# A change to a kernel

A Trainium2 kernel in raw Bass. Each change is traced through the code before it is run; then its result is given, and at the end why.

## The kernel

This version passes the check below. Parts that the changes do not touch are left out, as marked.

~~~python
from contextlib import ExitStack, contextmanager
from itertools import count
import concourse.bass as bass
from concourse import mybir
ALU = mybir.AluOpType
ACT = mybir.ActivationFunctionType
AX = mybir.AxisListType
F32 = mybir.dt.float32
P = 128
START = 1
BATCH = 8
T = 512
TOK = BATCH * T
SERIAL = count(1)
# ... lines 15 to 19 left out
class Signals:
    def __init__(self, nc, ctx):
        self.sets = [[ctx.enter_context(nc.semaphore(f"set{k}_{n}")) for n in range(SIGNALS)] for k in range(SETS)]
        self.ahead = [ctx.enter_context(nc.semaphore(f"ahead{n}")) for n in range(AHEAD)]
# ... lines 24 to 33 left out
    def set_back(self, eng):
        other = self.turn % SETS
        signals = self.sets[other][:self.used[other]]
# ... lines 37 to 56 left out
            def _(sp):
                POOLED[-1].set_back(sp)
# ... lines 59 to 64 left out
        loaded = POOLED[-1].ahead[POOLED[-1].loads]
# ... lines 66 to 68 left out
            def _(sp):
                load(sp, loaded, [(t[k][tuple([slice(None)] * len(tensors[k]))], src) for k, src in pairs])
        yield t, loaded, 16 * len(pairs)
class Chain:
    def __init__(self, eng, sem, i=0, per=0, before=0):
        self.eng, self.sem, self.base, self.per, self.n = eng, sem, i * per + before, per, 0
    def __call__(self, ins, signal=None, value=None):
        if signal is None:
            self.n += 1
            signal, value = self.sem, self.base + self.n
        ins.then_inc(signal, 1)
        self.eng.wait_ge(signal, START + value)
    def end(self):
        assert self.n == self.per, f"{self.n} steps of the chain in a pass, not {self.per}"
def load(queue, signal, pairs):
    for dst, src in pairs:
# ... lines 85 to 93 stand in the diff
        centered = dst if center else src
        LANES = BATCH // 2
        by_lane = lambda a: a.rearrange("p (r k) -> p k r", k=SPLIT)
# ... lines 97 to 102 stand in the diff
                for c in range(LANES):
                    pe.wait_ge(s["square_ready"], START + LANES * i + c + 1)
                    mm = pe.matmul(ps[32 * c:32 * c + 32, i, :], g["mean_mat"][:, 0:32], square[:, batch_cols(LANES * i + c)], start=True, stop=True)
                mm.then_inc(s["var_ready"], 1)
            for b in range(BATCH):
                if center:
                    pe.matmul(ps[:, b, :], g["center_mat"][:, :], src[:, batch_cols(b)], start=True, stop=True).then_inc(s["mean_ready"], 1)
# ... lines 110 to 121 left out
        def _(act):
            def deviations(i):
                act.wait_ge(s["sums_ready"], START + i + 1)
                act.activation(t["std"][:, i, :], t["var"][:, i, :], ACT.Sqrt, bias=eps_col).then_inc(s["std_ready"], 1)
            act.activation(t["warm"][:, :], g["eps"][:, 0:1], ACT.Sqrt)
            for b in range(BATCH):
                if center:
                    act.wait_ge(s["copied"], START + b + 1)
                act.activation(square[:, batch_cols(b)], centered[:, batch_cols(b)], ACT.Square).then_inc(s["square_ready"], 1)
                if b >= BATCH - 2:
                    deviations(b - BATCH + 2)
# ... lines 133 to 136 left out
                vec.tensor_tensor(t["own"][:, i, :], g["lanes"][:, :], ps[:, i, :], ALU.mult).then_inc(s["own_ready"], 1)
# ... lines 138 to 148 left out
                    vec.tensor_copy(dst[:, batch_cols(b)], ps[:, b, :]).then_inc(s["copied"], 1)
# ... lines 150 to 153 left out
                    vec.tensor_tensor(dst[:, cols], centered[:, cols], ps[:, 2 + b % 6, :], ALU.mult).then_inc(s["scaled"], 1)
# ... lines 155 to 173 left out
HD = 8
KT = T // P
BF16 = mybir.dt.bfloat16
LEVELS_Q = (0, 0, 1, 1, 0, 2)
LEVELS_K = (0, 1, 0, 1, 2, 0)
COMBOS = len(LEVELS_Q)
MAX_ROW = COMBOS * HD
CELL = 6 * HD
def after(b, per, k):
# ... lines 183 to 196 stand in the diff
        tensors |= {"bias": ([P, 3], F32), "wo": ([P, P], F32), "bo": ([P, 1], F32), "rows": ([P, 3, T], F32), "vturn": ([P, T], F32), "ctx": ([P, T], F32)}
        loads += [("bias", "L1a_bias"), ("wo", "L1a_wo"), ("bo", "L1a_bo")]
# ... lines 199 to 219 left out
    def order():
# ... lines 221 to 238 left out
        for item in LAST:
            yield item, (6, 7)
    place, fence, used, turn = {}, {}, {4: 0, 5: 0, 6: 0, 7: 0}, {4: 0, 5: 0, 6: 0, 7: 0}
    for item, banks in order():
        bank = min(banks, key=lambda k: turn[k])
# ... lines 244 to 250 stand in the diff
        parts_d, maxes_d, square_d = d["parts"], d["maxes"], d["square"]
# ... lines 252 to 254 left out
        def ready(eng, item):
            bank, k = place[item]
            eng.wait_ge(s[f"ready{bank}"], START + k + 1)
            return ps[:, bank, :]
        def taken(eng, item):
            bank, k = place[item]
            eng.wait_ge(s[f"taken{bank}"], START + k + 1)
        def taken_by(ins, item):
            ins.then_inc(s[f"taken{place[item][0]}"], 1)
# ... lines 264 to 270 stand in the diff
                    sp.dma_start(square_d[part].rearrange("(n d) (j m) -> (d j) n m", n=NH, m=32), t["rows"][:, part, :].rearrange("p (n m) -> p n m", n=NH)).then_inc(s["rows_written"], 16)
                sp.wait_ge(s["rows_written"], START + (b + 1) * 48)
                sp.wait_ge(s["lo_ready"], START + 2 * b)
                if b:
                    taken(sp, ("v", b - 1))
                for part, dst in enumerate((t["rest"][:, 0, :], t["rest"][:, 1, :], t["vturn"][:, :])):
                    sp.dma_start(dst, square_d[part]).then_inc(s["rows_back"], 16)
            def send(b):
                if b:
                    sp.wait_ge(s["first_stacked"], START + b * STACKED)
                    sp.wait_ge(s["second_stacked"], START + b * STACKED)
                sp.wait_ge(s["lo_ready"], START + 2 * b + 2)
                for part in range(2):
                    sp.dma_start(parts_d[part].rearrange("l p t -> p l t"), t["split"][:, :, part, :]).then_inc(s["written"], 16)
            def stack(b, half):
                signal = s["second_stacked"] if half else s["first_stacked"]
                pairs = slice(HALVES // 2 * half, HALVES // 2 * (half + 1))
# ... lines 288 to 294 stand in the diff
                            sp.dma_start(rows[64 * r + HD * c:64 * r + HD * (c + 1), b % 2, pairs, :], src[:, pairs, :]).then_inc(signal, 16)
            def put_maxima(b, k):
                sp.wait_ge(s["maxes_split"], START + 2 * b + k + 1)
                sp.dma_start(maxes_d[GH * k:GH * (k + 1)], t["maxsplit"][:, k, :, :]).then_inc(s["max_written"], 16)
                sp.wait_ge(s["max_written"], START + (2 * b + k + 1) * 16)
                for r in range(2):
                    src = maxes_d[GH * k:GH * (k + 1)].rearrange("(n r) l t -> r l n t", r=2)[r]
                    sp.dma_start(t["qs"][64 * r + MAX_ROW:64 * r + ROWS, b % 2, GH // 2 * k:GH // 2 * (k + 1), :], src).then_inc(s["max_stacked"], 16)
# ... lines 303 to 332 left out
                turn_context(BATCH - 1)
# ... lines 334 to 344 stand in the diff
                pool.wait_ge(s["written"], START + b * 32)
                for part in range(2):
                    rest, split = t["rest"][:, part, :], t["split"]
                    if not l1:
                        taken(pool, ("part", b, part))
                    own(pool.tensor_copy(split[:, 0, part, :], rest))
                    own(pool.tensor_tensor(rest, rest, split[:, 0, part, :], ALU.subtract))
                    own(pool.tensor_copy(split[:, 1, part, :], rest))
                    own(pool.tensor_tensor(split[:, 2, part, :], rest, split[:, 1, part, :], ALU.subtract), s["lo_ready"], 2 * b + part + 1)
            def split_maxima(b, k):
                taken(pool, ("turn", b, k))
                pool.wait_ge(s["max_written"], START + max(2 * b + k - 1, 0) * 16)
                row, split = t["maxrow"][:, k, :], t["maxsplit"][:, k, :, :]
# ... lines 358 to 360 left out
                own(pool.tensor_tensor(split[:, 2, :], row, split[:, 1, :], ALU.subtract), s["maxes_split"], 2 * b + k + 1)
# ... lines 362 to 369 left out
                    split_maxima(b + 1, 0)
# ... lines 371 to 377 stand in the diff
                what, b = item[:2]
                out = ps[:, bank, :]
                tokens = h[:, b * T:(b + 1) * T]
                if what == "max":
                    n, qt = item[2:]
                    if n == 0 and qt == 0:
                        pe.wait_ge(s["first_stacked"], START + (b + 1) * STACKED)
# ... lines 385 to 391 stand in the diff
                        for qt in range(KT):
                            taken(pe, ("max", b, n, qt))
                    for qt in range(KT):
                        mm = pe.transpose(out[0:GH, qt * P:(qt + 1) * P], t["negmax"][:, qt, GH * k:GH * (k + 1)], g["ident"][:, :])
                elif what == "part":
                    mm = pe.matmul(out, t["w"][:, item[2], :], tokens, start=True, stop=True)
                elif what == "v":
                    if l1:
                        pe.wait_ge(s["rows_back"], START + (b + 1) * 48)
# ... lines 401 to 414 left out
            def scores(b, u, pair):
                four, kt = divmod(u, KT)
                step = b * NH + u
                if step:
# ... lines 419 to 425 stand in the diff
                cell, bank = four % 2, 4 + four // 2
# ... lines 427 to 431 left out
                    pe.wait_ge(s[f"taken{spare}"], START + fence[b, spare])
# ... lines 433 to 439 stand in the diff
                side(item)
# ... lines 441 to 445 left out
            for b in range(BATCH):
                for u in range(NH):
                    step = b * NH + u
                    if u % GH == 0:
                        pe.wait_ge(s["max_stacked"], START + (2 * b + u // GH + 1) * 32)
# ... lines 451 to 465 left out
        def _(act):
# ... lines 467 to 483 left out
            for b in range(BATCH):
                for u in range(NH):
# ... lines 486 to 495 left out
                    if u == GH + 1:
                        act.wait_ge(s["pv_done"], START + b * NH + GH)
                        if b:
                            ready(act, ("ctx", b - 1))
                        act.activation(t["o"][:, 0, :], ps[:, 4, :], ACT.Copy).then_inc(s["o_copied"], 1)
# ... lines 501 to 507 stand in the diff
                    n, qt = item[2:]
                    out = ready(vec, item)
                    if qt == 0 and n % GH == 0 and b:
                        ready(vec, ("turn", b - 1, n // GH))
                    taken_by(vec.tensor_reduce(t["negmax"][:, qt, n:n + 1], out, AX.X, ALU.max, negate=True), item)
# ... lines 513 to 519 stand in the diff
                if l1:
                    vec.wait_ge(s["ctx_written"], START + b * 16)
# ... lines 522 to 557 left out
            copy_second(BATCH - 1)
            share_first(BATCH - 1)
# ... lines 560 to 573 stand in the diff
               "kvc": ([32, 2, T], F32), "kvsq": ([32, T], F32), "qc": ([64, T], F32), "mean32": ([32, P], F32)}
    loads = [("sel", "sel")] + [(a, "L3a_" + a) for a in ("wkv", "gkv", "wq", "wkdec", "wqdec", "wvdec", "wkrope", "wqrope", "wo", "cos", "sin", "masks")]
# ... lines 576 to 625 left out
        bank = bank_of(item)
        place[item] = (bank, used[bank])
        used[bank] += 1
    signals = ("loaded pool_ready ready6 ready7 taken6 taken7 squared rooted scaled rope_made nope_written rope_written0 rope_written1 first_stacked second_stacked max_written "
               "max_stacked turned_ready exp_ready pv_done o_copied pool vec")
    with stage(nc, "L3a", tensors, signals) as (block, t, s):
        h, x, ps = g["h"], g["x"], g["ps"]
# ... lines 633 to 646 left out
        def _(sp):
            load(sp, s["loaded"], [(t[a][tuple(slice(None) for _ in tensors[a][0])], w[b]) for a, b in loads])
# ... lines 649 to 660 left out
            def stack(b, half):
                signal = s["second_stacked"] if half else s["first_stacked"]
                pairs = slice(HALVES // 2 * half, HALVES // 2 * (half + 1))
                if b > 1:
                    sp.wait_ge(s["turned_ready"], START + (b - 2) * NH * KT + NH * KT // 2 * (half + 1))
# ... lines 666 to 672 stand in the diff
                        for ab in range(2):
                            src = rope_d[1 - part, half, ab].rearrange("(m n r) t -> r m n t", r=2, n=HALVES // 2)[r]
                            at = 64 * r + NOPE + ROPE // 2 * ab
                            sp.dma_start(rows[at:at + ROPE // 2, b % 2, pairs, :], src).then_inc(signal, 16)
            def put_maxima(b, k):
                taken(sp, ("turn", b, k))
                sp.dma_start(row_d[GH * k:GH * (k + 1)], t["maxrow"][:, k, :]).then_inc(s["max_written"], 16)
                sp.wait_ge(s["max_written"], START + (2 * b + k + 1) * 16)
                for r in range(2):
                    src = row_d[GH * k:GH * (k + 1)].rearrange("(o n r) t -> r o n t", r=2, o=1)[r]
# ... lines 683 to 700 left out
        def _(pool):
# ... lines 702 to 713 stand in the diff
                    for ab in range(2):
                        taken(pool, ("rope", b, part, half, ab))
                    pool.wait_ge(s[f"rope_written{k % 2}"], START + (2 * b + k // 2) * 16)
                    prod = t["prod"][:, k % 2, :, :]
                    pool.tensor_tensor(t["rope"][:, k % 2, 0, :], prod[:, 0, :], prod[:, 3, :], ALU.subtract).then_inc(s["rope_made"], 1)
                    pool.tensor_tensor(t["rope"][:, k % 2, 1, :], prod[:, 2, :], prod[:, 1, :], ALU.add).then_inc(s["rope_made"], 1)
        @block.tensor
        def _(pe):
            pe.wait_ge(s["loaded"], START + LOADED)
            pe.wait_ge(s["pool_ready"], START + 1)
# ... lines 724 to 727 left out
            def side(item):
# ... lines 729 to 733 left out
                if what == "max":
                    n, qt = item[2:]
# ... lines 736 to 742 stand in the diff
                    for r in range(2):
                        taken(pe, ("max", b, GH * k + GH - 2 + r, KT - 1))
                    for qt in range(KT):
                        mm = pe.transpose(out[0:GH, qt * P:(qt + 1) * P], t["negmax"][:, qt, GH * k:GH * (k + 1)], g["ident"][:, :])
# ... lines 747 to 778 left out
            def scores(b, u, pair):
                four, kt = divmod(u, KT)
                step = b * NH + u
                if step:
# ... lines 783 to 789 stand in the diff
            def values(b, u):
                four, kt = divmod(u, KT)
                cell, bank = four % 2, 4 + four // 2
# ... lines 793 to 795 left out
                    pe.wait_ge(s["o_copied"], START + max(2 * b - 1 + u // (2 * KT), 0))
# ... lines 797 to 803 stand in the diff
                side(item)
# ... lines 805 to 809 left out
            for b in range(BATCH):
                for u in range(NH):
                    if u % GH == 0:
                        pe.wait_ge(s["max_stacked"], START + (2 * b + u // GH + 1) * 32)
# ... lines 814 to 826 left out
        def _(act):
# ... lines 828 to 849 left out
            for b in range(BATCH):
                for u in range(NH):
                    kt = u % KT
# ... lines 853 to 865 left out
        def _(vec):
# ... lines 867 to 869 left out
            def maxima(b, i):
                for item in pair_of_maxima(b, i):
                    n, qt = item[2:]
# ... lines 873 to 875 left out
                    taken_by(vec.tensor_reduce(t["negmax"][:, qt, n:n + 1], out[:, 0:(qt + 1) * P], AX.X, ALU.max, negate=True), item)
            def take(item):
# ... lines 878 to 886 left out
                if what == "rms":
# ... lines 888 to 891 left out
                    vec.scalar_tensor_tensor(out=kvc, in0=kvc, scalar=t["gkv"][:, 0:1], in1=t["kvsq"][:, :], op0=ALU.mult, op1=ALU.mult).then_inc(s["scaled"], 1)
# ... lines 893 to 899 left out
                    taken_by(vec.tensor_tensor(prod[:, 1, :], t["sin"][:, :], out, ALU.mult), item)
# ... lines 901 to 907 stand in the diff
                    if b:
# ... lines 909 to 940 left out
SUB = 32
CHUNK = 2 * SUB
# ... lines 943 to 945 left out
def memory(nc, g, w):
    compact = ([P, BATCH, SUB], F32)
    tensors = {"ww": ([P, P], F32), "wr": ([P, P], F32), "tables": ([P, 11, SUB], F32), "cols": ([P, 4], F32), "scalars": ([P, 6], F32), "rowsel": ([P, SUB], F32), "rowpick": ([P, P], F32),
# ... lines 949 to 954 left out
    with stage(nc, "l0a", tensors, names) as (block, t, s):
        h, x, ps = g["h"], g["x"], g["ps"]
# ... lines 957 to 960 left out
        spread = lambda a: a.rearrange("p (o m) -> p o m", o=1).broadcast_to([P, BATCH, SUB])
# ... lines 962 to 967 left out
        def _(sp):
            load(sp, s["loaded"], [(t["ww"][:, :], w["L0a_ww"]), (t["wr"][:, :], w["L0a_wr"]), (t["tables"][:, :, :], w["L0a_tables"]), (t["cols"][:, :], w["L0a_cols"]),
                                   (t["rowsel"][:, :], w["L0a_rowsel"]), (t["rowpick"][:, :], w["L0a_rowpick"])])
        @block.gpsimd
        def _(pool):
# ... lines 973 to 981 left out
            def keys_of_state(k):
                c, ahead = k
                at = lambda shift, n: bass.ds(c * CHUNK + (ahead * CHUNK + shift), n)
# ... lines 985 to 992 left out
                pool.tensor_tensor(t["KT"][:, :, :], t["kt"][:, :, at(0, CHUNK)], tail, ALU.mult).then_inc(s["keys_ready"], 1)
# ... lines 994 to 1131 left out
                own(vec.tensor_tensor(t["masks"][:, n, :], table(power), table(mask), ALU.mult))
            own(vec.tensor_scalar(t["masks"][:, 0:2, :], t["masks"][:, 0:2, :], -1.0, None, ALU.mult), s["tables_ready"], 1)
# ... lines 1134 to 1151 left out
                        own(vec.tensor_tensor(out, gram(0), spread(t["masks"][:, n, :]), ALU.mult))
# ... lines 1153 to 1157 left out
                        own(vec.tensor_tensor(t["I"][:, a, :, :], gram(1), spread(t["masks"][:, 2, :]), ALU.mult))
# ... lines 1159 to 1209 left out
    tensors = {"in_w": ([P, 4 * P], F32), "in_b": ([P, 4], F32), "conv_w": ([P, 2, 4], F32), "conv_b": ([P, 2], F32),
               "c_w": ([P, 2, 16], F32), "D": ([P, 2], F32), "out_w": ([P, 2, P], F32), "out_b": ([P, 1], F32),
               "sixteenth": ([16, P], F32), "padded": ([P, 2, T + 3], F32), "silu_z": ([P, 2, T], F32), "conv": ([P, 2, T], F32),
               "xc": ([P, 2, T], F32), "c": ([16, T], F32), "gate": ([P, T], F32), "y": ([P, 2, T], F32), "res": ([P, T], F32)}
    with stage(nc, "l0b", tensors, "loaded pads_set sixteenth_set in_ready xi_ready z_ready conv_done xc_ready c_ready c_copied mean_ready gate_ready y_ready out_ready res_ready vec done") as (block, t, s):
        h, xn, x, ps = g["h"], g["xn"], g["x"], g["ps"]
        @block.sync
        def _(sp):
            load(sp, s["loaded"], [(t["in_w"][:, :], w["L0b_in_w"]), (t["in_b"][:, :], w["L0b_in_b"]), (t["conv_w"][:, :, :], w["L0b_conv_w"]),
                                   (t["conv_b"][:, :], w["L0b_conv_b"]), (t["c_w"][:, :, :], w["L0b_c_w"]), (t["D"][:, :], w["L0b_D"]),
                                   (t["out_w"][:, :, :], w["L0b_out_w"]), (t["out_b"][:, :], w["L0b_out_b"])])
        LOADED = 16 * 8
        @block.gpsimd
        def _(pool):
            pool.memset(t["padded"][:, :, 0:3], 0.0).then_inc(s["pads_set"], 1)
            pool.memset(t["sixteenth"][:, :], 1.0 / 16).then_inc(s["sixteenth_set"], 1)
# ... lines 1226 to 1294 left out
    tensors = {"w": ([P, 4 * P], F32), "bias": ([P, 4], F32), "q": ([P, 2, T], F32), "k": ([P, 2, T], F32), "v": ([P, 2, T], F32),
               "gate": ([P, 2, T], F32), "kv": ([P, T], F32), "sum": ([P, T], F32), "qg": ([P, T], F32), "one": ([P, T], F32)}
    with stage(nc, "l1b", tensors, "loaded ones_set products_ready parts_ready vec parts_used") as (block, t, s):
        h, x, ps = g["h"], g["x"], g["ps"]
        @block.sync
        def _(sp):
            load(sp, s["loaded"], [(t["w"][:, :], w["L1b_w"]), (t["bias"][:, :], w["L1b_bias"])])
        @block.gpsimd
        def _(pool):
            pool.memset(t["one"][:, :], 1.0).then_inc(s["ones_set"], 1)
        @block.tensor
        def _(pe):
            pe.wait_ge(s["loaded"], START + 32)
            with pe.Fori(0, BATCH // 2) as pair:
                for o in range(2):
                    pe.wait_ge(s["parts_ready"], START + pair * 8)
                    for e in range(4):
                        pe.matmul(ps[:, 4 * o + e, :], t["w"][:, e * P:(e + 1) * P], h[:, batch_cols(pair * 2 + o)], start=True, stop=True).then_inc(s["products_ready"], 1)
        @block.scalar
        def _(act):
            act.wait_ge(s["loaded"], START + 32)
            with act.Fori(0, BATCH // 2) as pair:
                for o in range(2):
                    act.wait_ge(s["parts_used"], START + pair * 2)
                    for e, (part, func) in enumerate((("q", ACT.Identity), ("k", ACT.Identity), ("v", ACT.Identity), ("gate", ACT.Sigmoid))):
                        act.wait_ge(s["products_ready"], START + pair * 8 + 4 * o + e + 1)
                        act.activation(t[part][:, o, :], ps[:, 4 * o + e, :], func, bias=t["bias"][:, e:e + 1]).then_inc(s["parts_ready"], 1)
# ... lines 1322 to 1336 left out
PAIRS = LOCAL_HEADS // 2
# ... lines 1338 to 1342 left out
    tensors = {"wqk": ([P, 8, P], F32), "wv": ([P, T], F32), "wo": ([P, PAIRS, P], F32), "scales": ([P, 4], F32), "raw": ([P, 4, T], F32), "tables": ([P, 2, 2, 2, T], F32), "rowsel": ([P, 32], F32),
               "headsel": ([P, 2, PAIRS], F32), "rowpick": ([P, 2, P], F32), "band": ([P, 2, T], F32), "bandb": ([P, 2, T], BF16), "identb": ([P, P], BF16), "hs": ([P, 2, T], F32),
               "sq": ([P, 4, 2, T], F32), "prod": ([P, 4, T], F32), "rope": ([P, 4, 2, T], F32), "rows": ([P, T], F32), "q_inverse": ([P, 2, UNITS, PAIRS], F32), "qk": ([P, 2, 8, T], F32),
               "v": ([P, 2, 4, T], F32), "vs": ([P, 2, 4, T], F32), "negmax": ([P, LAG + 1, 4], F32), "biases": ([P, LAG + 1, 4], F32), "sum": ([P, LAG + 1, 4], F32), "inverse": ([P, LAG + 1, 4], F32),
               "probs": ([P, LAG + 1, 4, P], F32), "turned": ([P, 2, T], F32), "o": ([P, PAIRS, T], F32)}
# ... lines 1348 to 1378 left out
        bank = bank_of(item)
# ... lines 1380 to 1382 left out
        h, ps = g["h"], g["ps"]
# ... lines 1384 to 1614 left out
                    vec.tensor_scalar(t["rows"][:, :], t["rows"][:, :], 1e-12, None, ALU.max).then_inc(s["rows_floored"], 1)
# ... lines 1616 to 1651 left out
                vec.tensor_reduce(t["negmax"][:, U % (LAG + 1), :], ps[:, U % 2, :].rearrange("p (m c) -> p m c", m=4), AX.X, ALU.max, negate=True).then_inc(s["found"], 1)
# ... lines 1653 to 1671 left out
FF_TILES = 3
# ... lines 1673 to 1676 left out
        def _(act):
            act.activation(dst[0:half, :], g["h"][0:half, :], ACT.Copy)
        @block.vector
        def _(vec):
            now = dst[:, :].rearrange("p (b t) -> p b t", t=T)
            before = g["h"][:, :].rearrange("p (b t) -> p b t", t=T)
            vec.memset(now[half:P, :, 0:1], 0.0)
            vec.tensor_copy(now[half:P, :, 1:T], before[half:P, :, 0:T - 1])
def gated_feed_forward(nc, g, w, layer):
    tensors = {"w1": ([P, 6, P], F32), "b1": ([P, 6], F32), "w2": ([P, 3, P], F32), "b2": ([P, 1], F32), "gelu": ([P, 2, FF_TILES, T], F32)}
    with stage(nc, f"l3f{layer}", tensors, "loaded up_ready gelu_ready gated_ready down_ready added") as (block, t, s):
        f, h, ps = g["xn"], g["h"], g["ps"]
        @block.sync
        def _(sp):
            load(sp, s["loaded"], [((t[a][:, :] if a[0] == "b" else t[a][:, :, :]), w[f"L3f{layer}_{a}"]) for a in ("w1", "b1", "w2", "b2")])
        @block.tensor
        def _(pe):
            pe.wait_ge(s["loaded"], START + 64)
            with pe.Fori(0, BATCH) as b:
                for e in range(6):
                    pe.wait_ge(s["gated_ready"], START + b * 3)
                    pe.matmul(ps[:, e, :], t["w1"][:, e, :], f[:, batch_cols(b)], start=True, stop=True).then_inc(s["up_ready"], 1)
                pe.wait_ge(s["added"], START + b)
                for e in range(3):
                    pe.wait_ge(s["gated_ready"], START + b * 3 + e + 1)
                    mm = pe.matmul(ps[:, 6, :], t["w2"][:, e, :], t["gelu"][:, 0, e, :], start=(e == 0), stop=(e == 2))
                mm.then_inc(s["down_ready"], 1)
        @block.scalar
        def _(act):
            act.wait_ge(s["loaded"], START + 64)
            with act.Fori(0, BATCH) as b:
                act.wait_ge(s["down_ready"], START + b)
                for e in range(3):
                    act.wait_ge(s["up_ready"], START + b * 6 + 2 * e + 2)
                    act.activation(t["gelu"][:, 0, e, :], ps[:, 2 * e + 1, :], ACT.Gelu, bias=t["b1"][:, 2 * e + 1:2 * e + 2]).then_inc(s["gelu_ready"], 1)
        @block.vector
        def _(vec):
            vec.wait_ge(s["loaded"], START + 64)
            with vec.Fori(0, BATCH) as b:
                for e in range(3):
                    vec.wait_ge(s["gelu_ready"], START + b * 3 + e + 1)
                    vec.scalar_tensor_tensor(out=t["gelu"][:, 0, e, :], in0=ps[:, 2 * e, :], scalar=t["b1"][:, 2 * e:2 * e + 1], in1=t["gelu"][:, 0, e, :],
                                             op0=ALU.add, op1=ALU.mult).then_inc(s["gated_ready"], 1)
                vec.wait_ge(s["down_ready"], START + b + 1)
                vec.scalar_tensor_tensor(out=h[:, batch_cols(b)], in0=ps[:, 6, :], scalar=t["b2"][:, 0:1], in1=h[:, batch_cols(b)], op0=ALU.add, op1=ALU.add).then_inc(s["added"], 1)
# ... lines 1722 to 1724 left out
        def _(vec):
            vec.tensor_tensor(g["x"][:, :], g["x"][:, :], g["h"][:, :], ALU.add)
# ... lines 1727 to 1731 left out
    tensors = {"in_w": ([P, 4 * P], F32), "conv_w": ([P, 2, 4], F32), "conv_b": ([P, 2], F32), "x_w": ([P, 2, P], F32), "w_dt": ([P, 2], F32), "b_dt": ([P, 2], F32),
               "A": ([P, 2, STATES], F32), "D": ([P, 2], F32), "out_w": ([P, 2, P], F32), "pick": ([P, 2 * STATES + 1, P], F32), "taps": ([P, 2, 4, P], F32),
               "padded": ([P, 2, T + 3], F32), "silu_z": double, "xc": double, "rows": ([P, T], F32), "rest": ([P, T], F32), "parts": ([P, 2, T], BF16), "pickb": ([P, 2 * STATES, P], BF16),
               "dt": double, "e": tile, "log": tile, "series": tile, "du": double, "B": ([P, 2, T], F32), "decay": double, "Bx": double, "state": tile, "hc": double}
# ... lines 1736 to 1755 left out
        bank = 6 + item[2] % 2 if item[0] in ("in", "conv") else 7 if item[0] == "u" else 6
# ... lines 1757 to 1759 left out
        h, xn, x, ps = g["h"], g["xn"], g["x"], g["ps"]
# ... lines 1761 to 1773 left out
        def _(sp):
            load(sp, s["loaded"], [((t[a][:, :] if n == 2 else t[a][:, :, :]), w["L2b_" + a]) for a, n in loads])
# ... lines 1776 to 1931 left out
                    own(vec.tensor_tensor(rest[0:PARTS, :], t["rows"][0:PARTS, :], parts[0:PARTS, :], ALU.subtract))
# ... lines 1933 to 1995 left out
EXPERTS = 8
# ... lines 1997 to 2012 left out
    tensors = {"w": ([P, EXPERTS], F32), "bias": (grid, F32), "logits": (grid, F32), "order": (grid, F32), "hot": (grid, F32), "hot2": (grid, F32), "a": (grid, F32),
               "top": (flat, F32), "top2": (flat, F32), "rank": (flat, F32), "sum": (flat, F32), "share": (grid, F32),
               "parts": ([P, TILES, 3, EXPERTS], BF16), "identb": ([P, P], BF16)}
# ... lines 2016 to 2019 left out
        def _(sp):
            load(sp, s["loaded"], [(t["w"][:, :], w[name + "_w"]), (t["bias"][:, :, :], w[name + "_bias"]), (t["order"][:, :, :], w["order"])])
        @block.gpsimd
        def _(pool):
            for half in route:
                pool.memset(half[:, :], 0.0).then_inc(s["route_cleared"], 1)
            pool.tensor_copy(t["identb"][:, :], g["ident"][:, :]).then_inc(s["route_cleared"], 1)
# ... lines 2027 to 2039 left out
        def _(act):
            act.wait_ge(s["exp_wanted"], START + 1)
            act.activation(t["a"][:, :, :], t["a"][:, :, :], ACT.Exp).then_inc(s["exp_ready"], 1)
            act.wait_ge(s["route_cleared"], START + len(route) + 1)
            for n in range(BATCH):
                act.wait_ge(s["turned"], START + n + 1)
                for half in route:
                    act.activation(half[0:3 * EXPERTS, n * T:(n + 1) * T], ps[0:3 * EXPERTS, n, :], ACT.Copy)
# ... lines 2048 to 2118 left out
        def _(sp):
            load(sp, s["loaded"], [(whole(t[a]), w[b]) for a, b in loads])
            sp.wait_ge(g["sent"], SENT)
            for k in range(LOADS):
                sp.dma_start(t["slots"][:, k * PER:(k + 1) * PER, :, :].rearrange("p n k d -> p n (k d)"), sent_d[k * PER * BLOCK:(k + 1) * PER * BLOCK].rearrange("(n p k) d -> p n (k d)", p=P, k=2)).then_inc(s[f"slots{k}"], 16)
            sp.wait_ge(g["returned"], RETURNED)
            for k in range(BATCH):
                sp.dma_start(t["done"][:, 4 * k:4 * k + 4, :], done_d[k * T:(k + 1) * T].rearrange("(n p) d -> p n d", p=P)).then_inc(s[f"done{k}"], 16)
# ... lines 2127 to 2382 left out
        def _(pool):
            pool.wait_ge(loaded, LOADED)
            pool.tensor_copy(t["pickb"][:, :, :], t["pick"][:, :, :]).then_inc(s["pick_ready"], 1)
# ... lines 2386 to 2401 left out
        def _(vec):
            with vec.Fori(0, BATCH) as b:
                for e in range(EXPERTS):
                    vec.wait_ge(s["route_ready"], START + b * EXPERTS + e + 1)
                    vec.wait_ge(s["used"], START + (b * 7 + e - 1 if e >= 2 else b * 7))
                    vec.tensor_tensor(t["weighted"][:, e % 2, :], h[:, batch_cols(b)], ps[:, e % 2, :], ALU.mult).then_inc(s["weighted"], 1)
                vec.wait_ge(s["out_ready"], START + b + 1)
                vec.tensor_tensor(x[:, batch_cols(b)], x[:, batch_cols(b)], ps[:, 4, :], ALU.add).then_inc(s["added"], 1)
def two_way_scan(nc, g, w):
# ... lines 2411 to 2418 left out
    with stage(nc, "l3b", tensors, names) as (block, t, s):
# ... lines 2420 to 2428 left out
        def _(sp):
            load(sp, s["loaded"], [((t[a][:, :] if n == 2 else t[a][:, :, :] if n == 3 else t[a][:, :, :, :]), w["L3b_" + a]) for a, n in loads])
        @block.gpsimd
        def _(pool):
            pool.memset(t["padded"][:, :, :], 0.0).then_inc(s["pool_ready"], 1)
            pool.memset(t["one"][:, :], 1.0).then_inc(s["pool_ready"], 1)
            pool.memset(t["mean"][:, :], 1.0 / (2 * P)).then_inc(s["pool_ready"], 1)
            pool.memset(t["xpad"][:, :, :, :], 0.0).then_inc(s["pool_ready"], 1)
# ... lines 2437 to 2493 left out
        def _(act):
# ... lines 2495 to 2497 left out
            with act.Fori(0, BATCH) as b:
# ... lines 2499 to 2522 left out
                for i in range(8):
# ... lines 2524 to 2526 left out
                    for st in tiles(d):
                        lo, hi = beyond(d, st)
                        sign, bias = (1.0, t["ncols"][:, st, i:i + 1]) if d == 0 else (-1.0, t["cols"][:, st, i:i + 1])
# ... lines 2530 to 2599 left out
def scratch(nc):
    shapes = {"parts": ([2, 3, P, T], BF16), "maxes": ([HEADS, 3, T], BF16), "square": ([4, P, T], F32), "rope": ([2, 2, 2, P, T], F32), "nope": ([2, P, T], F32), "row": ([HEADS, T], F32), "sent": ([SLOTS + TOK, ROW], F32), "done": ([TOK + SLOTS, P], F32)}
    return {k: nc.dram_tensor("scratch_" + k, shape, dt, kind="Internal").ap() for k, (shape, dt) in shapes.items()}
def program(nc, w, out, stages):
    w = w | {"scratch": scratch(nc)}
    with ExitStack() as ctx:
# ... lines 2606 to 2615 left out
            def _(sp):
                x_loaded = load(sp, s["x_loaded"], [(g["x"][:, :], w["x"]), (g["lanes"][:, :], w["lanes"]), (g["from_lane"][:, :, :], w["from_lane"]), (g["center_mat"][:, :], w["center_mat"])])
                sp.wait_ge(s["blank_ready"], START + 1)
                for k in range(BLOCKS):
                    sp.dma_start(w["scratch"]["sent"][k * BLOCK:(k + 1) * BLOCK].rearrange("(p k) d -> p (k d)", p=P), g["blank"][:, :]).then_inc(g["blank_sent"], 16)
                for k in range(TOK // BLOCK):
                    sp.dma_start(w["scratch"]["done"][k * BLOCK:(k + 1) * BLOCK].rearrange("(p k) d -> p (k d)", p=P), g["blank"][:, 0:2 * P]).then_inc(g["blank_sent"], 16)
                sp.wait_ge(s["x_loaded"], START + x_loaded)
            @block.gpsimd
            def _(pool):
                pool.memset(g["blank"][:, :], 0.0).then_inc(s["blank_ready"], 1)
                pool.memset(g["mean_mat"][:, :], 1.0 / P)
                pool.memset(g["eps"][:, 0:1], 1e-5)
                pool.memset(g["eps"][:, 1:2], 1e-6)
                pool.memset(g["ident"][:, :], 1.0).then_inc(s["zeroed"], 1)
                pool.wait_ge(s["zeroed"], START + 1)
                pool.affine_select(out=g["ident"][:, :], in_=g["ident"][:, :], compare_op=ALU.is_equal, fill=0.0, base=0, pattern=[[-1, P]], channel_multiplier=1)
        for run in stages:
            run(nc, g, w)
        with stage(nc, "end", {}, "x_stored") as (block, t, s):
            @block.sync
            def _(sp):
# ... lines 2638 to 2645 stand in the diff
def stage_l0b(nc, g, w):
    norm(nc, g, w)
    with nc.sbuf_tensor(f"xn{next(SERIAL)}", [P, TOK], F32) as xn:
        g["xn"] = xn
        normalize(nc, "l0b_norm", g, g["h"], xn, g["eps"][:, 0:1], weight=w["L0b_norm_w"], bias=w["L0b_norm_b"])
# ... lines 2651 to 2659 left out
def stage_l2f(nc, g, w):
    with linear_weights(nc, w, "L2e") as weights:
        norm(nc, g, w)
        with nc.sbuf_tensor(f"route{next(SERIAL)}", [P, TOK], BF16) as route_parts, nc.sbuf_tensor(f"route{next(SERIAL)}", [P, TOK], F32) as route_rows:
            route = (route_parts, route_rows)
# ... lines 2665 to 2678 stand in the diff
def stage_l2b(nc, g, w):
    norm(nc, g, w)
    with nc.sbuf_tensor(f"xn{next(SERIAL)}", [P, TOK], F32) as xn:
        g["xn"] = xn
        normalize(nc, "l2b_norm", g, g["h"], xn, g["eps"][:, 1:2], center=False, weight=w["L2b_norm_w"])
# ... lines 2684 to 2687 left out
def stage_l3f(nc, g, w):
    norm(nc, g, w)
    for layer in range(2):
        local_attention(nc, g, w, layer)
        with nc.sbuf_tensor(f"xn{next(SERIAL)}", [P, TOK], F32) as xn:
# ... lines 2693 to 2699 left out
def layout(inp):
# ... lines 2701 to 2767 left out
    first = (i // 2 == j // 2) & (i < j)
# ... lines 2769 to 2809 left out
    spread = lambda a: np.tile(a.T, (4, 1))
# ... lines 2811 to 2851 left out
~~~

## The check

Each version is built for the chip and then run in the instruction-level simulator with its race detector on. The run must end, and the outputs must be finite and agree with the reference within bounds. A version can fail by a data race, a semaphore race, a deadlock, NaN or inf, wrong values, a read of memory that it has not written, or a refusal by the build. The simulator fills memory that was never written with NaN and refuses most reads of bytes that still belong to an earlier tile.

## Change 1, to the kernel above

~~~diff
--- before.py
+++ after.py
@@ -85,9 +85,9 @@
         queue.dma_start(dst, src).then_inc(signal, 16)
     return 16 * len(pairs)
 SPLIT = 16
-def normalize(nc, name, g, src, dst, eps_col, center=True, weight=None, bias=None):
+def normalize(nc, name, g, src, dst, eps_col, center=True, weight=None, bias=None, meanwhile=None):
     tensors = {"square": ([P, TOK], F32), "wb": ([P, 2], F32), "warm": ([P, 1], F32), "own": ([P, 2, T], F32), "var": ([P, 2, SPLIT], F32), "std": ([P, 2, SPLIT], F32), "inverse": ([P, 2, T], F32)}
-    signals = "wb_loaded mean_ready copied square_ready var_ready own_ready sums_ready std_ready inverse_ready spread scaled"
+    signals = "wb_loaded mean_ready copied square_ready var_ready own_ready sums_ready std_ready inverse_ready spread scaled set"
     with stage(nc, name, tensors, signals) as (block, t, s):
         ps, square = g["ps"], t["square"]
         loads = [(t["wb"][:, k:k + 1], x) for k, x in enumerate((weight, bias)) if x is not None]
@@ -97,6 +97,10 @@
         @block.sync
         def _(sp):
             load(sp, s["wb_loaded"], loads)
+        @block.gpsimd
+        def _(pool):
+            if meanwhile is not None:
+                meanwhile(Chain(pool, s["set"]))
         @block.tensor
         def _(pe):
             def variances(i):
@@ -183,14 +187,14 @@
     return b * per + k if k > 0 else b * per
 NH = HEADS
 GH = NH // 2
-def paired_attention(nc, g, w, kind, d):
+def paired_attention(nc, g, w, kind, d, ks, vaug):
     l1 = kind == "L1a"
     scale = {"L1a": 8 ** -0.5, "L2a": P ** -0.5}[kind]
     PARTS = 3 if l1 else 2
     HALVES = NH // 2
     ROWS = MAX_ROW + 3
-    tensors = {"split": ([P, 3, 2, T], BF16), "rest": ([P, 2, T], F32), "qs": ([P, 2, HALVES, T], BF16), "ks": ([P, 2, HALVES, T], BF16), "negmax": ([P, KT, NH], F32),
-               "maxrow": ([GH, 2, T], F32), "maxsplit": ([GH, 2, 3, T], BF16), "vaug": ([P, 2, KT, NH * CELL], F32), "pt": ([P, 2, KT, T], F32), "o": ([P, 2, T], F32),
+    tensors = {"split": ([P, 3, 2, T], BF16), "rest": ([P, 2, T], F32), "qs": ([P, 2, HALVES, T], BF16), "negmax": ([P, KT, NH], F32),
+               "maxrow": ([GH, 2, T], F32), "maxsplit": ([GH, 2, 3, T], BF16), "pt": ([P, 2, KT, T], F32), "o": ([P, 2, T], F32),
                "sel": ([P, 4, P], F32), "sums": ([P, T], F32), "w": ([P, 3, P], F32)}
     loads = [("sel", "sel"), ("w", kind + "_w")]
     if l1:
@@ -244,7 +248,7 @@
         turn[bank] = len(place) + 1
         place[item] = (bank, used[bank])
         used[bank] += 1
-    signals = ("loaded pool_ready ready4 ready5 ready6 ready7 taken4 taken5 taken6 taken7 hi_ready lo_ready written first_stacked second_stacked rows_written rows_back maxes_split max_written "
+    signals = ("loaded ready4 ready5 ready6 ready7 taken4 taken5 taken6 taken7 hi_ready lo_ready written first_stacked second_stacked rows_written rows_back maxes_split max_written "
                "max_stacked turned_ready exp_ready pv_done o_copied ctx_written ctx_back added pool vec")
     with stage(nc, kind, tensors, signals) as (block, t, s):
         h, x, ps = g["h"], g["x"], g["ps"]
@@ -264,7 +268,6 @@
         @block.sync
         def _(sp):
             load(sp, s["loaded"], [((t[a][:, :] if len(tensors[a][0]) == 2 else t[a][:, :, :]), w[b]) for a, b in loads])
-            sp.wait_ge(s["pool_ready"], START + 1)
             def shuffle(b):
                 for part in range(3):
                     taken(sp, ("part", b, part))
@@ -288,7 +291,7 @@
                 if b > 1:
                     sp.wait_ge(s["turned_ready"], START + (b - 2) * NH * KT + NH * KT // 2 * (half + 1))
                 sp.wait_ge(s["written"], START + b * 32 + 32)
-                for part, (rows, levels) in enumerate(((t["qs"], LEVELS_Q), (t["ks"], LEVELS_K))):
+                for part, (rows, levels) in enumerate(((t["qs"], LEVELS_Q), (ks, LEVELS_K))):
                     for c, level in enumerate(levels):
                         for r in range(2):
                             src = parts_d[part, level].rearrange("(n r d) t -> r d n t", r=2, d=HD)[r]
@@ -334,11 +337,6 @@
         @block.gpsimd
         def _(pool):
             own = Chain(pool, s["pool"])
-            for r in range(2):
-                own(pool.memset(t["ks"][64 * r + 32:64 * r + 64, :, :, :], 1.0))
-            own(pool.memset(t["vaug"][:, :, :, :], 0.0))
-            cells = t["vaug"][:, :, :, :].rearrange("p e kt (n c) -> p (e kt) n c", c=CELL)
-            own(pool.memset(cells[:, :, :, 3 * HD:4 * HD], 1.0), s["pool_ready"], 1)
             def split_parts(b):
                 if l1:
                     pool.wait_ge(s["rows_back"], START + (b + 1) * 48)
@@ -371,7 +369,6 @@
         @block.tensor
         def _(pe):
             pe.wait_ge(s["loaded"], START + LOADED)
-            pe.wait_ge(s["pool_ready"], START + 1)
             def side(item):
                 bank, k = place[item]
                 pe.wait_ge(s[f"taken{bank}"], START + k)
@@ -385,7 +382,7 @@
                     if n == GH and qt == 0:
                         pe.wait_ge(s["second_stacked"], START + (b + 1) * STACKED)
                     rows = row_tile(n % 2, MAX_ROW)
-                    mm = pe.matmul(out, t["qs"][rows, b % 2, n // 2, qt * P:(qt + 1) * P], t["ks"][rows, b % 2, n // 2, :], start=True, stop=True)
+                    mm = pe.matmul(out, t["qs"][rows, b % 2, n // 2, qt * P:(qt + 1) * P], ks[rows, b % 2, n // 2, :], start=True, stop=True)
                 elif what == "turn":
                     k = item[2]
                     for n in range(GH * k + GH - 2, GH * k + GH):
@@ -419,7 +416,7 @@
                     pe.wait_ge(s["exp_ready"], START + 4 * (step - 1) + 2 * pair + 2)
                 for r in range(2):
                     rows = row_tile(r, ROWS)
-                    pe.matmul(ps[:, 2 * pair + r, :], t["ks"][rows, b % 2, 2 * four + pair, kt * P:(kt + 1) * P], t["qs"][rows, b % 2, 2 * four + pair, :],
+                    pe.matmul(ps[:, 2 * pair + r, :], ks[rows, b % 2, 2 * four + pair, kt * P:(kt + 1) * P], t["qs"][rows, b % 2, 2 * four + pair, :],
                               start=True, stop=True).then_inc(s["turned_ready"], 1)
             def values(b, u):
                 four, kt = divmod(u, KT)
@@ -433,7 +430,7 @@
                 pe.wait_ge(s["exp_ready"], START + b * NH * KT + 4 * u + 4)
                 for j in range(4):
                     at = (4 * four + j) * CELL + 2 * HD * (1 - cell)
-                    mm = pe.matmul(ps[32 * j:32 * (j + 1), bank, :], t["vaug"][:, b % 2, kt, at:at + 32], t["pt"][:, u % 2, j, :],
+                    mm = pe.matmul(ps[32 * j:32 * (j + 1), bank, :], vaug[:, b % 2, kt, at:at + 32], t["pt"][:, u % 2, j, :],
                                    start=(cell == 0 and kt == 0), stop=(cell == 1 and kt == KT - 1))
                 mm.then_inc(s["pv_done"], 1)
             for item in FIRST:
@@ -501,7 +498,6 @@
         @block.vector
         def _(vec):
             vec.wait_ge(s["loaded"], START + LOADED)
-            vec.wait_ge(s["pool_ready"], START + 1)
             own = Chain(vec, s["vec"])
             def maxima(b, i):
                 for item in pair_of_maxima(b, i):
@@ -513,7 +509,7 @@
             def place_values(b):
                 out = ready(vec, ("v", b))
                 vec.wait_ge(s["pv_done"], START + max(b - 1, 0) * NH)
-                cells = t["vaug"][:, b % 2, :, :].rearrange("p kt (n c) -> p kt n c", c=CELL)[:, :, :, 2 * HD:3 * HD]
+                cells = vaug[:, b % 2, :, :].rearrange("p kt (n c) -> p kt n c", c=CELL)[:, :, :, 2 * HD:3 * HD]
                 taken_by(vec.tensor_copy(cells, out.rearrange("p (kt n d) -> p kt n d", kt=KT, d=HD)), ("v", b))
             def share_first(b):
                 out = ready(vec, ("sums", b))
@@ -560,14 +556,14 @@
             share_second(BATCH - 1)
             if l1:
                 add_out(BATCH - 1)
-def rotary_attention(nc, g, w, d):
+def rotary_attention(nc, g, w, d, ks, vaug):
     NOPE, ROPE = HD, 32
     KEYED = NOPE + ROPE
     ROWS = KEYED + 1
     HALVES = NH // 2
     scale = KEYED ** -0.5
     first = lambda kt: kt * P
-    tensors = {"qs": ([P, 2, HALVES, T], F32), "ks": ([P, 2, HALVES, T], F32), "negmax": ([P, KT, NH], F32), "maxrow": ([GH, 2, T], F32), "vaug": ([P, 2, KT, NH * CELL], F32),
+    tensors = {"qs": ([P, 2, HALVES, T], F32), "negmax": ([P, KT, NH], F32), "maxrow": ([GH, 2, T], F32),
                "pt": ([P, 2, KT, T], F32), "o": ([P, 2, T], F32), "sel": ([P, 4, P], F32), "sums": ([P, T], F32), "nope": ([P, 2, T], F32), "prod": ([P, 2, 4, T], F32), "rope": ([P, 2, 2, T], F32),
                "wkv": ([P, 32], F32), "gkv": ([32, 1], F32), "wq": ([P, 64], F32), "wkdec": ([32, P], F32), "wqdec": ([64, P], F32), "wvdec": ([32, P], F32), "wkrope": ([P, 4, P], F32),
                "wqrope": ([64, 4, P], F32), "wo": ([P, P], F32), "cos": ([P, T], F32), "sin": ([P, T], F32), "masks": ([P, 2, 3, P], F32), "masksb": ([P, 2, 3, P], BF16),
@@ -666,7 +662,7 @@
                 sp.wait_ge(s["nope_written"], START + (b + 1) * 32)
                 for k in range(2):
                     sp.wait_ge(s[f"rope_written{k}"], START + (b + 1) * 32)
-                for part, rows in enumerate((t["qs"], t["ks"])):
+                for part, rows in enumerate((t["qs"], ks)):
                     for r in range(2):
                         src = nope_d[part].rearrange("(n r d) t -> r d n t", r=2, d=NOPE)[r]
                         sp.dma_start(rows[64 * r:64 * r + NOPE, b % 2, pairs, :], src[:, pairs, :]).then_inc(signal, 16)
@@ -702,12 +698,7 @@
             own = Chain(pool, s["pool"])
             own(pool.memset(t["mean32"][:, :], 1.0 / 32))
             pool.wait_ge(s["loaded"], START + LOADED)
-            own(pool.tensor_copy(t["masksb"][:, :, :, :], t["masks"][:, :, :, :]))
-            for r in range(2):
-                own(pool.memset(t["ks"][64 * r + 32:64 * r + 64, :, :, :], 1.0))
-            own(pool.memset(t["vaug"][:, :, :, :], 0.0))
-            cells = t["vaug"][:, :, :, :].rearrange("p e kt (n c) -> p (e kt) n c", c=CELL)
-            own(pool.memset(cells[:, :, :, 3 * HD:4 * HD], 1.0), s["pool_ready"], 1)
+            own(pool.tensor_copy(t["masksb"][:, :, :, :], t["masks"][:, :, :, :]), s["pool_ready"], 1)
             for b in range(BATCH):
                 for k in range(4):
                     part, half = divmod(k, 2)
@@ -736,7 +727,7 @@
                     if n % GH == 0 and qt == 0:
                         pe.wait_ge(s["second_stacked" if n else "first_stacked"], START + (b + 1) * STACKED)
                     rows = row_tile(n % 2, KEYED)
-                    pe.matmul(out[:, 0:(qt + 1) * P], t["qs"][rows, b % 2, n // 2, qt * P:(qt + 1) * P], t["ks"][rows, b % 2, n // 2, 0:(qt + 1) * P], start=True, stop=False)
+                    pe.matmul(out[:, 0:(qt + 1) * P], t["qs"][rows, b % 2, n // 2, qt * P:(qt + 1) * P], ks[rows, b % 2, n // 2, 0:(qt + 1) * P], start=True, stop=False)
                     mm = masked(out[:, qt * P:(qt + 1) * P], n % 2, 1)
                 elif what == "turn":
                     k = item[2]
@@ -783,7 +774,7 @@
                     pe.wait_ge(s["exp_ready"], START + 4 * (step - 1) + 2 * pair + 2)
                 for r in range(2):
                     rows = row_tile(r, ROWS)
-                    pe.matmul(ps[:, 2 * pair + r, first(kt):T], t["ks"][rows, b % 2, 2 * four + pair, kt * P:(kt + 1) * P], t["qs"][rows, b % 2, 2 * four + pair, first(kt):T],
+                    pe.matmul(ps[:, 2 * pair + r, first(kt):T], ks[rows, b % 2, 2 * four + pair, kt * P:(kt + 1) * P], t["qs"][rows, b % 2, 2 * four + pair, first(kt):T],
                               start=True, stop=False)
                 for r in range(2):
                     masked(ps[:, 2 * pair + r, kt * P:(kt + 1) * P], r, 2).then_inc(s["turned_ready"], 1)
@@ -797,7 +788,7 @@
                 pe.wait_ge(s["exp_ready"], START + b * NH * KT + 4 * u + 4)
                 for j in range(4):
                     at = (4 * four + j) * CELL + 2 * HD * (1 - cell)
-                    mm = pe.matmul(ps[32 * j:32 * (j + 1), bank, first(kt):T], t["vaug"][:, b % 2, kt, at:at + 32], t["pt"][:, u % 2, j, first(kt):T],
+                    mm = pe.matmul(ps[32 * j:32 * (j + 1), bank, first(kt):T], vaug[:, b % 2, kt, at:at + 32], t["pt"][:, u % 2, j, first(kt):T],
                                    start=(cell == 0 and kt == 0), stop=(cell == 1 and kt == KT - 1))
                 mm.then_inc(s["pv_done"], 1)
             for item in begun(0) + [("v", 0)] + begun(1):
@@ -901,7 +892,7 @@
                 if what == "v":
                     out = ready(vec, item)
                     vec.wait_ge(s["pv_done"], START + max(b - 1, 0) * NH)
-                    cells = t["vaug"][:, b % 2, :, :].rearrange("p kt (n c) -> p kt n c", c=CELL)[:, :, :, 2 * HD:3 * HD]
+                    cells = vaug[:, b % 2, :, :].rearrange("p kt (n c) -> p kt n c", c=CELL)[:, :, :, 2 * HD:3 * HD]
                     taken_by(vec.tensor_copy(cells, out.rearrange("p (kt n d) -> p kt n d", kt=KT, d=HD)), item)
                 if what == "sums":
                     out = ready(vec, item)
@@ -2638,8 +2629,19 @@
                 sp.dma_start(out, g["x"][:, :]).then_inc(s["x_stored"], 16)
                 sp.wait_ge(s["x_stored"], START + 16)
         POOLED[-1].close(nc)
-def norm(nc, g, w):
-    normalize(nc, "norm", g, g["x"], g["h"], g["eps"][:, 0:1])
+def norm(nc, g, w, meanwhile=None):
+    normalize(nc, "norm", g, g["x"], g["h"], g["eps"][:, 0:1], meanwhile=meanwhile)
+@contextmanager
+def prepared_rows(nc, g, w, dt):
+    with nc.sbuf_tensor(f"ks{next(SERIAL)}", [P, 2, NH // 2, T], dt) as ks, nc.sbuf_tensor(f"vaug{next(SERIAL)}", [P, 2, KT, NH * CELL], F32) as vaug:
+        def fill(own):
+            for r in range(2):
+                own(own.eng.memset(ks[64 * r + 32:64 * r + 64, :, :, :], 1.0))
+            cells = vaug[:, :, :, :].rearrange("p e kt (n c) -> p (e kt) n c", c=CELL)
+            for at, size, value in ((0, 3 * HD, 0.0), (3 * HD, HD, 1.0), (4 * HD, CELL - 4 * HD, 0.0)):
+                own(own.eng.memset(cells[:, :, :, at:at + size], value))
+        norm(nc, g, w, fill)
+        yield ks, vaug
 def stage_l1b(nc, g, w):
     norm(nc, g, w)
     cumulative_attention(nc, g, w)
@@ -2665,14 +2667,14 @@
             router(nc, g, w, "L2r", route)
             linear_experts(nc, g, weights, "L2e", route)
 def stage_l1a(nc, g, w):
-    norm(nc, g, w)
-    paired_attention(nc, g, w, "L1a", w["scratch"])
+    with prepared_rows(nc, g, w, BF16) as (ks, vaug):
+        paired_attention(nc, g, w, "L1a", w["scratch"], ks, vaug)
 def stage_l2a(nc, g, w):
-    norm(nc, g, w)
-    paired_attention(nc, g, w, "L2a", w["scratch"])
+    with prepared_rows(nc, g, w, BF16) as (ks, vaug):
+        paired_attention(nc, g, w, "L2a", w["scratch"], ks, vaug)
 def stage_l3a(nc, g, w):
-    norm(nc, g, w)
-    rotary_attention(nc, g, w, w["scratch"])
+    with prepared_rows(nc, g, w, F32) as (ks, vaug):
+        rotary_attention(nc, g, w, w["scratch"], ks, vaug)
 def stage_l0a(nc, g, w):
     norm(nc, g, w)
     memory(nc, g, w)
~~~

### Trace

1. Hunks in order.
- `normalize` gains `meanwhile=None` and a twelfth signal, `set`.
- `normalize` gains a gpsimd program, `meanwhile(Chain(pool, s["set"]))`.
- `paired_attention` takes `ks, vaug`; its tensors lose both names.
- Its signals lose `pool_ready`. The sp, pe and vec waits on it go, and so do the pool's memsets that led up to its increment.
- Uses in stack, max matmul, scores, values and place_values are renamed from `t["ks"]`, `t["vaug"]` to the arguments.
- `rotary_attention` gets the same renames. Its memsets go, and `pool_ready` moves to the `masksb` copy.
- `norm` passes `meanwhile` on. `prepared_rows` allocates ks and vaug, fills them during the norm and yields them.
- `stage_l1a`, `stage_l2a`, `stage_l3a` use it.

2. Does the chain count agree with itself? `Chain(pool, s["set"])` has i=0, per=0, before=0, so base is 0. The first call makes n=1, increments `set`, and waits for START+1=2. The third waits for 4, the fifth for 6. There are two ks memsets and three cell memsets, hence five increments, all by pool and all waited on by pool alone. `end()` is not called, so `per` of 0 is never asserted against. No other instruction increments `set` in the printed lines, so one increment meets each wait. The last wait also holds the pool program until the fifth memset has completed: the Skill's GPSIMD page says that completion gates whatever waits on the instruction's semaphore. Closed by `self.eng.wait_ge(signal, START + value)`.

3. Is there a semaphore for `set`? Names per stage are drawn from `self.sets`, SIGNALS long. The paired stage, by its two signal lines, still names 27 after losing one, against 12 in normalize, so the pool is long enough. Reset goes by `self.sets[other][:self.used[other]]`, a count per set and not a fixed list; where `used` is set is left out. Nothing printed ties it to eleven.

4. Are all bytes of vaug covered that the old code covered? HD=8 and CELL=48. The triples are (0, 24, 0.0), (24, 8, 1.0) and (32, 16, 0.0): columns 0 to 23, 24 to 31, 32 to 47. Together that is 48 with no gap and no overlap. Before, everything was zeroed and then 24 to 31 was set to one; the final bytes match. The first reading slice, with cell=0, is `at` = 4*four*48 + 16, columns 16 to 47 of the cell. With cell=1 it is columns 0 to 31. Both lie inside what is written, and columns 16 to 23 then get the values from `place_values`. For the last cell of a row, with j=3 and cell=1, the slice ends at column 32 of that cell, inside the tensor. The memset operands have partition plus three free dims, (e kt), n, c, the form that the removed ones memset had. All are on SBUF, in fp32, by GpSimd, which is legal.

5. Are all bytes of ks written under the new name before a read? The fill sets partitions 32..63 and 96..127 to 1.0 across both parities. In the paired kernel MAX_ROW = 6*8 = 48 and ROWS = 51. The stack DMAs write 64r+8c to 64r+8c+8 for c=0..5, rows 0..47; rows 48..50 keep ones. So `row_tile(r, 51)` reads rows 0..47 from DMA and 48..50 from memset. The stack loop now iterates over `(ks, LEVELS_K)`, the same object that the matmuls read. In the rotary kernel KEYED=40 and ROWS=41: nope rows 0..7, rope rows 8..39 (two blocks of 16), row 40 from memset. Its loop reads `(t["qs"], ks)`. Dtypes agree: BF16 for l1a and l2a, F32 for l3a, as the removed entries had.

6. Does losing `pool_ready` leave the stack DMA racing the memset? Rows 32..47 get ones and then DMA data, so order matters. The old wait was `sp.wait_ge(s["pool_ready"], START + 1)`. Now the memsets are in the norm's block, whose pool program ends only after step 2's wait. The attention is another `stage`, entered after `norm(nc, g, w, fill)` has returned. The lines that close a stage are left out. But the kernel already relies on that boundary for data: normalize's last `vec.tensor_tensor(dst[:, cols], ...)` writes h, and the attention's `pe.matmul(out, t["w"][...], tokens)` reads h, with no printed cross-stage semaphore except the stage end. The same boundary orders memset against DMA, place_values and PE reads. Since pool has observed completion before reaching it, the order is of completion and not merely of issue.

7. Does anything else in the paired kernel depend on `pool_ready`? The removed signal carried only the fills. PE still waits for `loaded`, then `first_stacked` before the first max; vec waits for `loaded`, then `ready`. `place_values` waits on `pv_done` before reusing a parity of vaug, as before. Would a leftover `s["pool_ready"]` fail the build? The printed sp, pool, pe and vec uses are all removed. The act opening is left out and cannot be settled; ACT reads neither ks nor vaug in any printed line. Pool's later `own` calls count from n=0 instead of 3, and each value is computed from `self.n`, so the shift is consistent.

8. Rotary pool: `mean32` is step 1 in `s["pool"]`; `masksb` now increments `pool_ready` to START+1, matching `pe.wait_ge(s["pool_ready"], START + 1)`. The earlier `mean32` memset was waited for by the chain before it, so pe's wait covers mean32 and masksb. It no longer needs to cover ks and vaug, by step 6.

9. Does the longer lifetime collide or overflow? With NH=16 (P/HD), ks is 2*8*512*2 = 16 KiB in bf16 or 32 KiB in fp32, and vaug is 2*4*768*4 = 24 KiB. In attention the same tensors exist as before, merely allocated outside. During the norm they sit beside square (16 KiB), own and inverse (4 KiB each) and small ones, about 24 KiB. The attention stage itself holds far more than 24 KiB beside them (rotary qs 32, pt 16, prod 16), so the peak is still in attention and does not grow. The `with` keeps both tensors through the yield, so normalize's buffers cannot overlap them. The fill is disjoint from all that normalize touches.

10. Neighbours in normalize: no PSUM for pool, no shared tensor with ACT, DVE or PE. The port pair shared with VectorE only blocks; it costs time. Where `meanwhile` is None the gpsimd program is empty. No printed line forbids that; it adds no instruction and no wait.

11. Python names: `prepared_rows` uses `contextmanager`, which is imported, and `NH`, `KT`, `CELL`, `HD`, all module globals. `own.eng` is set in `Chain.__init__`. Call argument orders match the new signatures, `(…, d, ks, vaug)` in both kernels. SERIAL makes tensor names unique.

12. Weighing: no fault found. The riskiest new access is the stack DMA into ks rows 32..47 after memsets made in an earlier stage; the chain's own wait, plus the stage boundary that h already needs, closes it. Residual doubt lies in the unseen ACT opening and stage code. The forecast is a pass.

Verdict before the run: it passes the check (chance of passing: 89 in 100).

### Result

The version passed the check. It also gave the right result on a Trainium2 chip.

## Why change 1 passed

A near version failed with a data race:

~~~text
RaceCondition: Serialization hazard (Pool instruction with Q7 core 0 writing SBUF partitions 32-47 then Pool instruction with Q7 core 2 writing SBUF partitions 32-47): the earlier instruction is Pool instruction #247 and engine Pool is only synchronized with Pool instructions through #246 when the current instruction issues; two Q7 cores both reading, or both writing, the same 16 SBUF partitions at the same time can corrupt data and hang the Pool engine (seen on trn2 hardware). Make the Pool engine wait for the earlier instruction's completion before it issues the current one.
Earlier instruction:
[cut]
~~~

From that version to this one:

~~~diff
--- before.py
+++ after.py
@@ -88,5 +88,5 @@
 def normalize(nc, name, g, src, dst, eps_col, center=True, weight=None, bias=None, meanwhile=None):
     tensors = {"square": ([P, TOK], F32), "wb": ([P, 2], F32), "warm": ([P, 1], F32), "own": ([P, 2, T], F32), "var": ([P, 2, SPLIT], F32), "std": ([P, 2, SPLIT], F32), "inverse": ([P, 2, T], F32)}
-    signals = "wb_loaded mean_ready copied square_ready var_ready own_ready sums_ready std_ready inverse_ready spread scaled"
+    signals = "wb_loaded mean_ready copied square_ready var_ready own_ready sums_ready std_ready inverse_ready spread scaled set"
     with stage(nc, name, tensors, signals) as (block, t, s):
         ps, square = g["ps"], t["square"]
@@ -101,5 +101,5 @@
         def _(pool):
             if meanwhile is not None:
-                meanwhile(pool)
+                meanwhile(Chain(pool, s["set"]))
         @block.tensor
         def _(pe):
@@ -2635,10 +2635,10 @@
 def prepared_rows(nc, g, w, dt):
     with nc.sbuf_tensor(f"ks{next(SERIAL)}", [P, 2, NH // 2, T], dt) as ks, nc.sbuf_tensor(f"vaug{next(SERIAL)}", [P, 2, KT, NH * CELL], F32) as vaug:
-        def fill(pool):
+        def fill(own):
             for r in range(2):
-                pool.memset(ks[64 * r + 32:64 * r + 64, :, :, :], 1.0)
+                own(own.eng.memset(ks[64 * r + 32:64 * r + 64, :, :, :], 1.0))
             cells = vaug[:, :, :, :].rearrange("p e kt (n c) -> p (e kt) n c", c=CELL)
             for at, size, value in ((0, 3 * HD, 0.0), (3 * HD, HD, 1.0), (4 * HD, CELL - 4 * HD, 0.0)):
-                pool.memset(cells[:, :, :, at:at + size], value)
+                own(own.eng.memset(cells[:, :, :, at:at + size], value))
         norm(nc, g, w, fill)
         yield ks, vaug
~~~

The riskiest spot is the run of five GpSimd memsets in `fill`. The two `ks` memsets start at partitions 32 and 96, and the three `vaug` memsets start at 0. Cores count from the operand's start, so core 0 writes partitions 32-47 in the first `ks` memset, while core 2 writes 32-47 in a `vaug` memset. The tensors differ, but the 16 partitions are the same.

The line that keeps this right is `self.eng.wait_ge(signal, START + value)` in `Chain.__call__`. Each memset goes through `own(own.eng.memset(...))`, so the next one issues only after the earlier one has completed. The five waits are for 2 to 6 on `set`, which in this stage only these memsets increment.

The near version called `meanwhile(pool)` and `pool.memset(...)` with no waits. Its message names core 0 and then core 2, both writing 32-47, with Pool synchronized only through #246. The pair is likely the first `ks` memset and the first `vaug` memset; the message cuts off before naming them. The deciding rule, that two cores may not write the same 16 partitions at once, comes from the message. The Trainium skill's GPSIMD page supports the need for the wait: consecutive Pool instructions are no barrier between cores, and completion gates only what waits on the semaphore.

The trace in hindsight. Step 2 decided it: the chain's wait makes Pool see each completion. The trace never asked why consecutive memsets need that wait. It looked for hazards across stages (step 6) and with other engines (step 10), and missed the overlap of cores on partitions 32-47.

Step 3 is false at "still names 27 after losing one": the two paired-stage signal lines name 28, and 29 before. Its conclusion that 12 fit still stands.

Step 9's "NH=16 (P/HD)" is inferred, since `HEADS` is not printed. Steps 6 and 7 rested on left-out stage closing and ACT lines, and step 3 on the unseen signal bookkeeping. The pass in the simulator settles these doubts for the check, and the correct result on the chip agrees.

To carry over. When GpSimd memsets are moved into a new block, check operands with different start partitions, not only of consecutive memsets, for two Q7 cores writing the same 16 partitions, even in different tensors, and check that between two such memsets a wait or an explicit drain makes Pool see the earlier one's completion.
